# Embedding gather, two pairwise-interaction layers and a three-layer MLP head

A Trainium2 kernel in raw Bass, and a series of changes to it. Each change is traced through the code, then its result is given.

The kernel handles 512 samples in 16 chunks of 32: the GpSimd queue gathers embedding rows into `found`, and the sync queue, with one load on the scalar queue, rearranges them through `x_rows` into `x_parts` and `x_wide`. Layer 0 forms pair sums in `sums` on the tensor engine, squares them on the scalar engine, and contracts seven tiles per chunk into `acc0`, which `evict0` turns into `h` and `direct`. Layer 1 multiplies `h` by spread rows on the vector engine into a three-slot ring `z`; for four groups of each five, three of the four combinations of the high and low parts of weights and products are contracted into `acc1`, while group 2 of each five is contracted whole in fp32. Reductions fill `feat_a` and the first 64 rows of `feat_b`, and three MLP layers run over an `early` and a `late` column range, reusing parts of `z`, `sums`, `acc0` and `spread`. Each engine runs its own program, and explicit semaphores with cumulative counts are the ordering between engines and DMA queues.

## The inputs

The reference program's inputs, by name, type and shape:

~~~text
dense_ctx: float32 [512, 16]
ids: int32 [512, 39]
tbl_0: float32 [12500, 16]
tbl_1: float32 [12500, 16]
tbl_2: float32 [1000, 16]
tbl_3: float32 [12500, 16]
tbl_4: float32 [1000, 16]
tbl_5: float32 [125000, 16]
tbl_6: float32 [12500, 16]
tbl_7: float32 [1250, 16]
tbl_8: float32 [1250, 16]
tbl_9: float32 [12500, 16]
tbl_10: float32 [1250, 16]
tbl_11: float32 [125000, 16]
tbl_12: float32 [12500, 16]
tbl_13: float32 [1000, 16]
tbl_14: float32 [1250, 16]
tbl_15: float32 [1250, 16]
tbl_16: float32 [1250, 16]
tbl_17: float32 [12500, 16]
tbl_18: float32 [12500, 16]
tbl_19: float32 [125000, 16]
tbl_20: float32 [125000, 16]
tbl_21: float32 [1000, 16]
tbl_22: float32 [12500, 16]
tbl_23: float32 [12500, 16]
tbl_24: float32 [1000, 16]
tbl_25: float32 [1000, 16]
tbl_26: float32 [1250, 16]
tbl_27: float32 [125000, 16]
tbl_28: float32 [1250, 16]
tbl_29: float32 [1000, 16]
tbl_30: float32 [1250, 16]
tbl_31: float32 [1250, 16]
tbl_32: float32 [1250, 16]
tbl_33: float32 [1250, 16]
tbl_34: float32 [1000, 16]
tbl_35: float32 [125000, 16]
tbl_36: float32 [1000, 16]
tbl_37: float32 [1000, 16]
tbl_38: float32 [125000, 16]
W_top1: float32 [208, 512]
b_top1: float32 [512]
W_top2: float32 [512, 256]
b_top2: float32 [256]
W_top3: float32 [256, 1]
L0_rec_W0: float32 [1521, 128]
L0_rec_W1: float32 [2496, 128]
~~~

## The kernel

This version passes the check below.

~~~python
from contextlib import ExitStack
import numpy as np
import concourse.bass as bass
from concourse import mybir
ALU = mybir.AluOpType
ACT = mybir.ActivationFunctionType
AX = mybir.AxisListType
F32 = mybir.dt.float32
F32R = mybir.dt.float32r
I32 = mybir.dt.int32
U32 = mybir.dt.uint32
P = 128
B = 512
F = 39
D = 16
HALF = 64
CB = 32
N = CB * D
CHUNKS = B // CB
DENSE = 16
M1, M2 = 512, 256
STEP = 8
FR = F + 1
QUADS = 4
SLOTS = FR * CB // P
GW = SLOTS * D
T0 = 7
DUOS = [[0, 1], [2, 3], [4, 5], [6]]
ND = len(DUOS)
G = 5
T1 = G * QUADS
SPREAD = [0]
WIDE = [1, 2, 3, 4]
SPREAD_FROM = [0, 14, 16, 37]
WIDE_FROM = [[2, 6], [30, 33], [10, 18], [22, 26]]
WHOLE = 2
VT = (G - 1) * QUADS
VG = G - 1
RING = 3
RING0 = 2
BUFS = 3
def is_v(n):
    return n % G != WHOLE
def v_count(n):
    return n // G * VG + n % G + (n % G < WHOLE)
def slot1(g):
    return QUADS * (VG if g == WHOLE else g - (g > WHOLE))
def rows_of(f):
    return [2 * QUADS * (f - STEP * q) + 2 * q for q in range(QUADS) if 0 <= f - STEP * q < 2 * STEP]
def pairs():
    order = [(f, f) for f in range(F)] + [(i, j) for i in range(F) for j in range(i + 1, F)]
    return [order[P * t:P * t + P] for t in range(T0)]
def build(nc, ids, table, select, w0a, w0b, mix, w1, wt1, bt1, wt2, bt2, wt3, dense, out):
    with ExitStack() as ctx:
        def sb(name, shape, dt=F32):
            return ctx.enter_context(nc.sbuf_tensor(name, shape, dt))
        def ps(name, shape):
            return ctx.enter_context(nc.psum_tensor(name, shape, F32))
        def sem(name):
            return ctx.enter_context(nc.semaphore(name))
        ids_sb = sb("ids_sb", [P, 1 + CHUNKS, SLOTS], I32)
        rows_sb = sb("rows_sb", [P, CHUNKS, SLOTS], U32)
        found = sb("found", [P, BUFS, 3, GW])
        x_rows = nc.dram_tensor("x_rows", (BUFS, 3, FR, N), F32, kind="Internal")
        x_wide = sb("x_wide", [P, len(WIDE), QUADS * N])
        x_parts = sb("x_parts", [P, BUFS, N], F32R)
        select_sb = sb("select_sb", [P, T0 + len(SPREAD), P], F32R)
        w0 = sb("w0", [P, T0, P])
        mix_sb = sb("mix_sb", [P, T0, F])
        w1_sb = sb("w1_sb", [P, T1, P])
        w1_hi = sb("w1_hi", [P, VT, P], F32R)
        w1_lo = sb("w1_lo", [P, VT, P], F32R)
        squares = sb("squares", [P, RING0, 2, N])
        z = sb("z", [P, RING, QUADS, N])
        z_hi = sb("z_hi", [P, RING, QUADS, N], F32R)
        z_lo = sb("z_lo", [P, RING, QUADS, N], F32R)
        staging = z[:, :, :, :].rearrange("p r a n -> p (r a n)")
        select_in = staging[:, 0:(T0 + len(SPREAD)) * P]
        w0b_sb = staging[:, (T0 + len(SPREAD)) * P:(2 * T0 + len(SPREAD)) * P]
        h = sb("h", [P, 2, N])
        direct = sb("direct", [HALF, N])
        cur1 = sb("cur1", [P, N])
        feat_a = sb("feat_a", [P, B])
        feat_b = sb("feat_b", [HALF + DENSE, B])
        wt1a_sb = sb("wt1a_sb", [P, M1])
        wt1b_sb = sb("wt1b_sb", [HALF + DENSE, M1])
        wt2_sb = sb("wt2_sb", [P, M1 // P, M2])
        wt3_sb = sb("wt3_sb", [P, M2 // P])
        bt1_sb = sb("bt1_sb", [P, M1 // P])
        bt2_sb = sb("bt2_sb", [P, M2 // P])
        y_sb = sb("y_sb", [1, B])
        spread = ps("spread", [P, QUADS, N])
        sums = ps("sums", [P, 2, N])
        acc0 = ps("acc0", [P, N])
        acc1 = ps("acc1", [P, N])
        hid1 = [z[:, 2, m, :] for m in range(M1 // P)]
        hid2 = [z[:, 0, m, :] for m in range(M2 // P)]
        hid1_acc = [sums[:, 0, :], sums[:, 1, :], acc0[:, :], spread[:, 0, :]]
        hid2_acc = [spread[:, 1 + m, :] for m in range(M2 // P)]
        y_acc = spread[0:1, 3, :]
        early, late = slice(0, B - CB), slice(B - CB, B)
        ids_in = sem("ids_in")
        select_in_done = sem("select_in_done")
        w0_in = sem("w0_in")
        mix_in = sem("mix_in")
        w1_in = sem("w1_in")
        mlp_in = sem("mlp_in")
        rows_ready = sem("rows_ready")
        select_ready = sem("select_ready")
        w0_ready = sem("w0_ready")
        mixed = sem("mixed")
        w1_hi_ready = sem("w1_hi_ready")
        w1_lo_ready = sem("w1_lo_ready")
        gathered = [sem(f"gathered_{b}") for b in range(BUFS)]
        found_hi_done = sem("found_hi_done")
        found_lo_done = sem("found_lo_done")
        rows_out = [sem(f"rows_out_{b}") for b in range(BUFS)]
        placed = [sem(f"placed_{b}") for b in range(BUFS)]
        wide_in = [sem(f"wide_in_{i}") for i in range(len(WIDE))]
        summed = sem("summed")
        squared = sem("squared")
        contracted0 = sem("contracted0")
        h_ready = sem("h_ready")
        evicted0 = sem("evicted0")
        reduced0 = sem("reduced0")
        spread_done = sem("spread_done")
        multiplied = sem("multiplied")
        half_multiplied = sem("half_multiplied")
        hi_done = sem("hi_done")
        half_hi_done = sem("half_hi_done")
        lo_done = sem("lo_done")
        contracted1_hi = sem("contracted1_hi")
        contracted1 = sem("contracted1")
        evicted1 = sem("evicted1")
        reduced1 = sem("reduced1")
        hid1_done = sem("hid1_done")
        hid1_relu = sem("hid1_relu")
        hid2_done = sem("hid2_done")
        hid2_relu = sem("hid2_relu")
        y_done = sem("y_done")
        y_ready = sem("y_ready")
        out_done = sem("out_done")
        def uses(c):
            return c // BUFS + 1
        def place(queue, c, half):
            b = c % BUFS
            queue.wait_ge(rows_out[b], 16 * uses(c))
            start = x_rows[b, half, 0, 0:1]
            queue.dma_start(x_parts[half:P:2, b, :].bitcast(F32),
                            bass.AP(start.tensor, start.offset, [[N, 2 * STEP], [STEP * N, QUADS], [1, N]])
                            ).then_inc(placed[b], 16)
        block = ctx.enter_context(nc.Block())
        @block.sync
        def _(sp):
            def lay_out(c):
                b = c % BUFS
                sp.wait_ge(found_lo_done, c + 1)
                start = x_rows[b, 0, 0, 0:1]
                sp.dma_start(bass.AP(start.tensor, start.offset, [[GW, P], [FR * N, 3], [1, GW]]),
                             found[:, b, :, :]).then_inc(rows_out[b], 16)
            def widen(c, i):
                if c:
                    sp.wait_ge(multiplied, G * (c - 1) + WIDE[i] + 1)
                def spread_row(parts, t, f, count):
                    sp.dma_start(x_wide[parts, i, t * N:(t + count) * N],
                                 x_rows[c % BUFS, 2, f:f + count, :].rearrange("f n -> (f n)").unsqueeze(0)
                                 .to_broadcast([parts.stop - parts.start, count * N])).then_inc(wide_in[i], 16)
                middle, outer = WIDE_FROM[i]
                spread_row(slice(32, 96), 0, middle, QUADS)
                if WIDE[i] == WHOLE:
                    spread_row(slice(0, 32), 0, middle, 1)
                    spread_row(slice(0, 32), 1, outer + 1, QUADS - 1)
                else:
                    spread_row(slice(0, 32), 0, outer, QUADS)
                spread_row(slice(96, P), 0, outer, QUADS)
            def bring(c):
                if c >= BUFS:
                    sp.wait_ge(placed[c % BUFS], 32 * uses(c - BUFS))
                    sp.wait_ge(multiplied, G * (c - BUFS + 1))
                lay_out(c)
                if c >= BUFS:
                    sp.wait_ge(spread_done, len(SPREAD) * (c - BUFS + 1))
                    sp.wait_ge(summed, ND * (c - BUFS + 1))
                place(sp, c, 0)
                if c:
                    place(sp, c, 1)
            sp.dma_start(ids_sb[:, :, :], ids).then_inc(ids_in, 16)
            sp.dma_start(w1_sb[:, :, :], w1).then_inc(w1_in, 16)
            for dst, src in ((wt1a_sb[:, :], wt1[HALF:HALF + P, :]),
                             (wt1b_sb[0:HALF, :], wt1[0:HALF, :]),
                             (wt1b_sb[HALF:, :], wt1[HALF + P:, :]),
                             (wt2_sb[:, :, :], wt2), (wt3_sb[:, :], wt3), (bt1_sb[:, :], bt1),
                             (bt2_sb[:, :], bt2), (feat_b[HALF:, :], dense)):
                sp.dma_start(dst, src).then_inc(mlp_in, 16)
            bring(0)
            widen(0, 0)
            widen(0, 1)
            bring(1)
            widen(0, 2)
            widen(0, 3)
            widen(1, 0)
            widen(1, 1)
            bring(2)
            widen(1, 2)
            widen(1, 3)
            for c in range(1, CHUNKS - 1):
                if c + 2 < CHUNKS:
                    bring(c + 2)
                for i in range(len(WIDE)):
                    widen(c + 1, i)
            sp.wait_ge(y_ready, 1)
            sp.dma_start(out, y_sb[:, :]).then_inc(out_done, 16)
            sp.wait_ge(out_done, 16)
        @block.gpsimd
        def _(pool):
            for c in range(CHUNKS):
                b = c % BUFS
                if c < 2:
                    pool.wait_ge(rows_ready, c + 1)
                if c >= BUFS:
                    pool.wait_ge(rows_out[b], 16 * uses(c - BUFS))
                for s in range(SLOTS):
                    pool.indirect_dma_start(
                        out=found[:, b, 2, s * D:s * D + D], out_offset=None, in_=table,
                        in_offset=bass.IndirectOffsetOnAxis(ap=rows_sb[:, c, s:s + 1], axis=0)
                    ).then_inc(gathered[b], 16)
        @block.scalar
        def _(act):
            def split(c):
                b = c % BUFS
                act.wait_ge(gathered[b], 16 * SLOTS * uses(c))
                nc.scalar.activation(found[:, b, 0, :].bitcast(F32R), found[:, b, 2, :],
                                     ACT.Copy).then_inc(found_hi_done, 1)
            def square(q):
                n = len(DUOS[q % ND])
                rows = slice(0, P) if n == 2 else slice(HALF, P)
                act.wait_ge(summed, q + 1)
                if q >= RING0:
                    act.wait_ge(contracted0, q - RING0 + 1)
                nc.scalar.activation(squares[rows, q % RING0, 0:n, :], sums[rows, 0:n, :], ACT.Square).then_inc(squared, 1)
            def evict0(c):
                par = c % 2
                act.wait_ge(contracted0, ND * (c + 1))
                if c >= 2:
                    act.wait_ge(multiplied, G * (c - 1))
                nc.scalar.activation(h[0:HALF, par, :], acc0[0:HALF, :], ACT.Relu, scale=0.5).then_inc(h_ready, 1)
                nc.scalar.activation(h[HALF:P, par, :], acc0[0:HALF, :], ACT.Relu, scale=0.5).then_inc(h_ready, 1)
                if c:
                    act.wait_ge(reduced0, c)
                nc.scalar.activation(direct[:, :], acc0[HALF:P, :], ACT.Relu, scale=0.5).then_inc(evicted0, 1)
            def evict1(c):
                act.wait_ge(contracted1, G * (c + 1))
                if c:
                    act.wait_ge(reduced1, c)
                nc.scalar.activation(cur1[:, :], acc1[:, :], ACT.Relu).then_inc(evicted1, 1)
            def high_part(n):
                act.wait_ge(multiplied, n + 1)
                if n >= RING and is_v(n - RING):
                    act.wait_ge(lo_done, v_count(n - RING))
                    act.wait_ge(contracted1_hi, v_count(n - RING))
                nc.scalar.activation(z_hi[:, n % RING], z[:, n % RING], ACT.Copy).then_inc(hi_done, 1)
            def hid1_act(m, batch):
                if m == 0 and batch == early:
                    act.wait_ge(mlp_in, 16 * 8)
                    act.wait_ge(contracted1, G * CHUNKS - 2)
                act.wait_ge(hid1_done, m + 1 + (M1 // P if batch == late else 0))
                nc.scalar.activation(hid1[m][:, batch], hid1_acc[m][:, batch], ACT.Relu,
                                     bias=bt1_sb[:, m:m + 1]).then_inc(hid1_relu, 1)
            def hid2_act(m, batch):
                act.wait_ge(hid2_done, m + 1 + (M2 // P if batch == late else 0))
                nc.scalar.activation(hid2[m][:, batch], hid2_acc[m][:, batch], ACT.Relu,
                                     bias=bt2_sb[:, m:m + 1]).then_inc(hid2_relu, 1)
            act.wait_ge(ids_in, 16)
            act.dma_start(select_in, select).then_inc(select_in_done, 16)
            act.dma_start(w0[:, :, :], w0a).then_inc(w0_in, 16)
            act.dma_start(w0b_sb, w0b).then_inc(w0_in, 16)
            act.dma_start(mix_sb[:, :, :], mix).then_inc(mix_in, 16)
            act.wait_ge(select_in_done, 16)
            nc.scalar.activation(select_sb[:, :, :].rearrange("p t m -> p (t m)"), select_in,
                                 ACT.Copy).then_inc(select_ready, 1)
            act.wait_ge(w1_in, 16)
            nc.scalar.activation(w1_hi[:, :, :], w1_sb[:, 0:VT, :], ACT.Copy).then_inc(w1_hi_ready, 1)
            split(0)
            place(act, 0, 1)
            for d in range(ND):
                square(d)
            split(1)
            evict0(0)
            act.wait_ge(half_multiplied, 1)
            nc.scalar.activation(z_hi[:, 0, 0:2], z[:, 0, 0:2], ACT.Copy).then_inc(half_hi_done, 1)
            act.wait_ge(multiplied, 1)
            nc.scalar.activation(z_hi[:, 0, 2:], z[:, 0, 2:], ACT.Copy).then_inc(hi_done, 1)
            for c in range(CHUNKS):
                for g in range(G):
                    n = G * c + g
                    if g == 0 and c < 2:
                        square(ND * (c + 1))
                    if g == 0 and c:
                        evict1(c - 1)
                    if n == 0:
                        high_part(1)
                    if g == 0 and c < 2:
                        square(ND * (c + 1) + 1)
                    if g < 2 and c + 1 < CHUNKS:
                        square(ND * (c + 1) + 2 + g)
                    if g > 2 and 0 < c < CHUNKS - 2:
                        square(ND * (c + 2) + g - 3)
                    if 0 < n < G * CHUNKS - 1 and is_v(n + 1):
                        high_part(n + 1)
                    if g == 2 and c + 1 < CHUNKS:
                        evict0(c + 1)
                    if g == 1 and c + 2 < CHUNKS:
                        split(c + 2)
                    if c == CHUNKS - 1 and g > 2:
                        for m in [[0, 1], [2, 3]][g - 3]:
                            hid1_act(m, early)
            hid2_act(0, early)
            evict1(CHUNKS - 1)
            hid2_act(1, early)
            for m in range(M1 // P):
                hid1_act(m, late)
            for m in range(M2 // P):
                hid2_act(m, late)
            act.wait_ge(y_done, 2)
            nc.scalar.activation(y_sb[:, :], y_acc, ACT.Copy).then_inc(y_ready, 1)
        @block.vector
        def _(dve):
            def split(c):
                b = c % BUFS
                dve.wait_ge(found_hi_done, c + 1)
                nc.vector.tensor_tensor(found[:, b, 1, :].bitcast(F32R), found[:, b, 2, :], found[:, b, 0, :],
                                        ALU.subtract).then_inc(found_lo_done, 1)
            def multiply(n):
                c, g = n // G, n % G
                if g == 0:
                    dve.wait_ge(h_ready, 2 * (c + 1))
                if g in SPREAD:
                    dve.wait_ge(spread_done, len(SPREAD) * c + SPREAD.index(g) + 1)
                    x = spread[:, :, :]
                else:
                    dve.wait_ge(wide_in[WIDE.index(g)], 16 * (4 if g == WHOLE else 3) * (c + 1))
                    x = x_wide[:, WIDE.index(g), :].rearrange("p (t n) -> p t n", n=N)
                if n >= RING and is_v(n - RING):
                    dve.wait_ge(lo_done, v_count(n - RING))
                elif n >= RING:
                    dve.wait_ge(contracted1, n - RING + 1)
                nc.vector.tensor_tensor(z[:, n % RING], x,
                                        h[:, c % 2, :].unsqueeze(1).to_broadcast([P, QUADS, N]),
                                        ALU.mult).then_inc(multiplied, 1)
            def low_part(n):
                dve.wait_ge(hi_done, v_count(n))
                if n >= RING and is_v(n - RING):
                    dve.wait_ge(contracted1, n - RING + 1)
                nc.vector.tensor_tensor(z_lo[:, n % RING], z[:, n % RING], z_hi[:, n % RING],
                                        ALU.subtract).then_inc(lo_done, 1)
            def reduce0(c):
                dve.wait_ge(evicted0, c + 1)
                nc.vector.tensor_reduce(feat_b[0:HALF, c * CB:c * CB + CB],
                                        direct[:, :].rearrange("p (b d) -> p b d", d=D), AX.X,
                                        ALU.add).then_inc(reduced0, 1)
            def reduce1(c):
                dve.wait_ge(evicted1, c + 1)
                nc.vector.tensor_reduce(feat_a[:, c * CB:c * CB + CB],
                                        cur1[:, :].rearrange("p (b d) -> p b d", d=D), AX.X,
                                        ALU.add).then_inc(reduced1, 1)
            dve.wait_ge(ids_in, 16)
            nc.vector.tensor_tensor(rows_sb[:, 0, :], ids_sb[:, 1, :], ids_sb[:, 0, :], ALU.add).then_inc(rows_ready, 1)
            nc.vector.tensor_tensor(rows_sb[:, 1:, :], ids_sb[:, 2:, :],
                                    ids_sb[:, 0:1, :].to_broadcast([P, CHUNKS - 1, SLOTS]),
                                    ALU.add).then_inc(rows_ready, 1)
            dve.wait_ge(w0_in, 32)
            nc.vector.tensor_tensor(w0[:, :, :], w0[:, :, :], w0b_sb.rearrange("p (t m) -> p t m", m=P),
                                    ALU.add).then_inc(w0_ready, 1)
            dve.wait_ge(mixed, 1)
            nc.vector.tensor_copy(w0[0:F, 0, :], acc1[0:F, 0:P]).then_inc(w0_ready, 1)
            split(0)
            dve.wait_ge(w1_hi_ready, 1)
            nc.vector.tensor_tensor(w1_lo[:, :, :], w1_sb[:, 0:VT, :], w1_hi[:, :, :],
                                    ALU.subtract).then_inc(w1_lo_ready, 1)
            dve.wait_ge(select_ready, 1)
            split(1)
            dve.wait_ge(h_ready, 2)
            dve.wait_ge(spread_done, 1)
            nc.vector.tensor_tensor(z[:, 0, 0:2], spread[:, 0:2, :],
                                    h[:, 0, :].unsqueeze(1).to_broadcast([P, 2, N]), ALU.mult).then_inc(half_multiplied, 1)
            nc.vector.tensor_tensor(z[:, 0, 2:], spread[:, 2:, :],
                                    h[:, 0, :].unsqueeze(1).to_broadcast([P, 2, N]), ALU.mult).then_inc(multiplied, 1)
            for c in range(CHUNKS):
                for g in range(G):
                    n = G * c + g
                    if n + 1 < G * CHUNKS:
                        multiply(n + 1)
                    if n == 2:
                        split(2)
                    if is_v(n):
                        low_part(n)
                    if n == 0:
                        reduce0(0)
                    if g == 1 and 0 < c < CHUNKS - 2:
                        split(c + 2)
                    if g == 1 and c:
                        reduce1(c - 1)
                    if g == G - 1 and c + 1 < CHUNKS:
                        reduce0(c + 1)
            reduce1(CHUNKS - 1)
        @block.tensor
        def _(pe):
            def add_up(q):
                c = q // ND
                if q % ND == 0:
                    pe.wait_ge(placed[c % BUFS], 32 * uses(c))
                if q:
                    pe.wait_ge(squared, q)
                for a, t in enumerate(DUOS[q % ND]):
                    last = nc.tensor.matmul(sums[:, a, :], select_sb[:, t, :], x_parts[:, c % BUFS, :],
                                            start=True, stop=True)
                last.then_inc(summed, 1)
            def keep_busy(acc, count):
                for _ in range(count):
                    nc.tensor.matmul(acc[:, :], select_sb[:, 0, :],
                                     select_sb[:, 0:N // P, :].rearrange("p t m -> p (t m)"), start=True, stop=True)
            def contract0(q):
                c, d = q // ND, q % ND
                if d == 0 and c:
                    pe.wait_ge(evicted0, c)
                pe.wait_ge(squared, q + 1)
                rows = slice(0, P) if d < ND - 1 else slice(HALF, P)
                for a, t in enumerate(DUOS[d]):
                    last = nc.tensor.matmul(acc0[:, :], w0[rows, t, :], squares[rows, q % RING0, a, :],
                                            start=(t == 0), stop=(t == T0 - 1))
                last.then_inc(contracted0, 1)
            def spread_out(n):
                c, i = n // G, SPREAD.index(n % G)
                if i:
                    pe.wait_ge(multiplied, G * c + SPREAD[i - 1] + 1)
                elif c:
                    pe.wait_ge(multiplied, G * (c - 1) + SPREAD[-1] + 1)
                for q in range(QUADS):
                    rows = slice(32 * q, 32 * q + 32)
                    last = nc.tensor.matmul(spread[:, q, :], select_sb[rows, T0 + i, :], x_parts[rows, c % BUFS, :],
                                            start=True, stop=True)
                last.then_inc(spread_done, 1)
            def contract1_hi(n):
                c, g, r = n // G, n % G, n % RING
                if g == 0 and c:
                    pe.wait_ge(evicted1, c)
                pe.wait_ge(*((hi_done, v_count(n)) if n else (half_hi_done, 1)))
                for a in range(QUADS):
                    t = slot1(g) + a
                    if n == 0 and a == 2:
                        pe.wait_ge(hi_done, 1)
                    nc.tensor.matmul(acc1[:, :], w1_hi[:, t, :], z_hi[:, r, a, :], start=(t == 0), stop=False)
                    last = nc.tensor.matmul(acc1[:, :], w1_lo[:, t, :], z_hi[:, r, a, :], start=False, stop=False)
                last.then_inc(contracted1_hi, 1)
            def contract1_lo(n):
                g, r = n % G, n % RING
                pe.wait_ge(lo_done, v_count(n))
                for a in range(QUADS):
                    last = nc.tensor.matmul(acc1[:, :], w1_hi[:, slot1(g) + a, :], z_lo[:, r, a, :],
                                            start=False, stop=(g == G - 1 and a == QUADS - 1))
                last.then_inc(contracted1, 1)
            def contract1_whole(n, beside):
                r = n % RING
                pe.wait_ge(multiplied, n + 1)
                nc.tensor.matmul(acc1[:, :], w1_sb[0:HALF, VT, :], z[0:HALF, r, 0, :], start=False, stop=False)
                if beside is not None:
                    contract0(beside)
                for a in range(1, QUADS):
                    last = nc.tensor.matmul(acc1[:, :], w1_sb[:, VT + a, :], z[:, r, a, :],
                                            start=False, stop=False)
                last.then_inc(contracted1, 1)
            def hid1_of(m, batch):
                cols = slice(m * P, m * P + P)
                if m == 0 and batch == early:
                    pe.wait_ge(mlp_in, 16 * 8)
                    pe.wait_ge(reduced0, CHUNKS)
                    pe.wait_ge(reduced1, CHUNKS - 1)
                    pe.wait_ge(squared, ND * CHUNKS)
                if m == 2 and batch == early:
                    pe.wait_ge(evicted0, CHUNKS)
                if m == 3 and batch == early:
                    pe.wait_ge(multiplied, G * CHUNKS)
                if batch == late:
                    pe.wait_ge(hid1_relu, m + 1)
                nc.tensor.matmul(hid1_acc[m][:, batch], wt1b_sb[:, cols], feat_b[:, batch],
                                 start=True, stop=False)
                nc.tensor.matmul(hid1_acc[m][:, batch], wt1a_sb[:, cols], feat_a[:, batch],
                                 start=False, stop=True).then_inc(hid1_done, 1)
            def hid2_of(m, batch):
                if batch == late:
                    pe.wait_ge(hid2_relu, m + 1)
                for k in range(M1 // P):
                    if m == 0:
                        pe.wait_ge(hid1_relu, k + 1 + (M1 // P if batch == late else 0))
                    last = nc.tensor.matmul(hid2_acc[m][:, batch], wt2_sb[:, k, m * P:m * P + P], hid1[k][:, batch],
                                            start=(k == 0), stop=(k == M1 // P - 1))
                last.then_inc(hid2_done, 1)
            def y_of(batch):
                for k in range(M2 // P):
                    pe.wait_ge(hid2_relu, k + 1 + (M2 // P if batch == late else 0))
                    last = nc.tensor.matmul(y_acc[:, batch], wt3_sb[:, k:k + 1], hid2[k][:, batch],
                                            start=(k == 0), stop=(k == M2 // P - 1))
                last.then_inc(y_done, 1)
            pe.wait_ge(w0_ready, 1)
            pe.wait_ge(mix_in, 16)
            for t in range(T0):
                last = nc.tensor.matmul(acc1[0:F, 0:P], mix_sb[:, t, :], w0[:, t, :],
                                        start=(t == 0), stop=(t == T0 - 1))
            last.then_inc(mixed, 1)
            pe.wait_ge(select_ready, 1)
            keep_busy(acc0, 36)
            add_up(0)
            spread_out(0)
            pe.wait_ge(w0_ready, 2)
            for d in range(ND):
                if d + 1 < ND:
                    add_up(d + 1)
                contract0(d)
            keep_busy(acc1, 14)
            pe.wait_ge(w1_in, 16)
            pe.wait_ge(w1_lo_ready, 1)
            add_up(ND)
            contract1_hi(0)
            add_up(ND + 1)
            contract0(ND)
            contract1_lo(0)
            contract1_hi(1)
            add_up(ND + 2)
            contract0(ND + 1)
            contract1_lo(1)
            add_up(ND + 3)
            contract0(ND + 2)
            contract1_whole(2, ND + 3)
            spread_out(G)
            contract1_hi(3)
            contract1_lo(3)
            contract1_hi(4)
            for c in range(1, CHUNKS):
                for g in range(G):
                    n = G * c + g
                    if n == G:
                        add_up(2 * ND)
                    if g == 0:
                        contract1_lo(n - 1)
                    if n == G:
                        add_up(2 * ND + 1)
                        contract0(2 * ND)
                    if (n + 2) % G in SPREAD and n + 2 < G * CHUNKS:
                        spread_out(n + 2)
                    if g < 2 and c + 1 < CHUNKS:
                        add_up(ND * (c + 1) + 2 + g)
                        contract0(ND * (c + 1) + 1 + g)
                    if g > 2 and c + 2 < CHUNKS:
                        add_up(ND * (c + 2) + g - 3)
                    if g == G - 1 and c + 2 < CHUNKS:
                        contract0(ND * (c + 2))
                    if c == CHUNKS - 1 and g >= 2:
                        for m in [[0], [1], [2, 3]][g - 2]:
                            hid1_of(m, early)
                    if g and is_v(n - 1):
                        contract1_lo(n - 1)
                    if n and is_v(n):
                        contract1_hi(n)
                    elif n:
                        contract1_whole(n, ND * (c + 1) + ND - 1 if c + 1 < CHUNKS else None)
            hid2_of(0, early)
            contract1_lo(G * CHUNKS - 1)
            hid2_of(1, early)
            pe.wait_ge(reduced1, CHUNKS)
            for m in range(M1 // P):
                hid1_of(m, late)
            y_of(early)
            for m in range(M2 // P):
                hid2_of(m, late)
            y_of(late)
def layout(inputs):
    ids = np.ascontiguousarray(inputs["ids"]).astype(np.int32)
    tables = [np.ascontiguousarray(inputs[f"tbl_{f}"]) for f in range(F)]
    fields = list(range(F)) + [F - 1]
    starts = np.cumsum([0] + [t.shape[0] for t in tables])[fields].astype(np.int32)
    by_slot = np.zeros((P, 1 + CHUNKS, SLOTS), np.int32)
    by_slot[:, 0] = np.repeat(starts, CB).reshape(P, SLOTS)
    for c in range(CHUNKS):
        by_slot[:, 1 + c] = ids[c * CB:c * CB + CB, fields].T.reshape(P, SLOTS)
    from_w0 = np.asarray(inputs["L0_rec_W0"]).reshape(F, F, P)
    w0a, w0b = np.zeros((2, T0 * P, P), np.float32)
    select = np.zeros((P, T0 + len(SPREAD), P), np.float32)
    mix = np.zeros((T0 * P, F), np.float32)
    for t, tile_pairs in enumerate(pairs()):
        for r, (i, j) in enumerate(tile_pairs, HALF if t == T0 - 1 else 0):
            w0a[t * P + r] = from_w0[i, j]
            if i != j:
                w0b[t * P + r] = from_w0[j, i]
            for f in (i, j):
                row = rows_of(f)[0]
                select[row:row + 2, t, r] = 1.0
                mix[t * P + r, f] = -1.0 if i != j else 2.0
    w1 = np.zeros((P, T1, P), np.float32)
    from_w1 = np.asarray(inputs["L0_rec_W1"]).reshape(F, HALF, P)
    for i, g in enumerate(SPREAD):
        for q in range(QUADS):
            for a in range(2):
                f = SPREAD_FROM[q] + 2 * i + a
                row = [r for r in rows_of(f) if r // 32 == q][0]
                select[row:row + 2, T0 + i, HALF * a:HALF * a + HALF] = 1.0
                w1[HALF * a:HALF * a + HALF, slot1(g) + q] = from_w1[f]
    for i, g in enumerate(WIDE):
        middle, outer = WIDE_FROM[i]
        for k in range(QUADS):
            first = g == WHOLE and k == 0
            for p in range(HALF if first else P):
                f = (middle if first or 32 <= p < 96 else outer) + k
                w1[p, slot1(g) + k] = from_w1[f, p % HALF]
    def by_tile(a):
        return np.ascontiguousarray(a.reshape(T0, P, -1).transpose(1, 0, 2))
    return {
        "ids": by_slot,
        "table": np.concatenate(tables),
        "select": select.reshape(P, (T0 + len(SPREAD)) * P),
        "w0a": by_tile(w0a),
        "w0b": by_tile(w0b).reshape(P, T0 * P),
        "mix": by_tile(mix),
        "w1": w1,
        "wt1": np.asarray(inputs["W_top1"]),
        "bt1": np.ascontiguousarray(np.asarray(inputs["b_top1"]).reshape(M1 // P, P).T),
        "wt2": np.ascontiguousarray(np.asarray(inputs["W_top2"]).reshape(M1 // P, P, M2).transpose(1, 0, 2)),
        "bt2": np.ascontiguousarray(np.asarray(inputs["b_top2"]).reshape(M2 // P, P).T),
        "wt3": np.ascontiguousarray(np.asarray(inputs["W_top3"]).reshape(M2 // P, P).T),
        "dense": np.ascontiguousarray(np.asarray(inputs["dense_ctx"]).T),
    }
def kernel(**inputs):
    import concourse.bacc as bacc
    from concourse.bass_utils import run_bass_kernel_spmd
    nc = bacc.Bacc("TRN2", target_bir_lowering=False, num_devices=1)
    arrays, args = {}, []
    for name, a in layout(inputs).items():
        arrays[f"in_{name}_dram"] = a
        args.append(nc.dram_tensor(f"in_{name}_dram", a.shape, mybir.dt.from_np(a.dtype), kind="ExternalInput").ap())
    args.append(nc.dram_tensor("out_0_dram", (1, B), F32, kind="ExternalOutput").ap())
    build(nc, *args)
    got = run_bass_kernel_spmd(nc, [arrays], core_ids=[0]).results[0]["out_0_dram"]
    return got.reshape(B, 1)
~~~

## The check

Each version is built for the chip and then run in the instruction-level simulator with its race detector on. The run must end, and the outputs must be finite and agree with the reference within bounds. A version can fail by a data race (a PSUM bank conflict among them), a semaphore race, a deadlock, NaN or inf, wrong values, a read of memory that it has not written, or a refusal by the build. The simulator fills memory that was never written with NaN and refuses most reads of bytes that still belong to an earlier tile.

## Change 1, to the kernel above

~~~diff
--- before.py
+++ after.py
@@ -185,13 +185,9 @@
                 if c:
                     place(sp, c, 1)
             sp.dma_start(ids_sb[:, :, :], ids).then_inc(ids_in, 16)
+            sp.dma_start(w0[:, :, :], w0a).then_inc(w0_in, 16)
+            sp.dma_start(w0b_sb, w0b).then_inc(w0_in, 16)
             sp.dma_start(w1_sb[:, :, :], w1).then_inc(w1_in, 16)
-            for dst, src in ((wt1a_sb[:, :], wt1[HALF:HALF + P, :]),
-                             (wt1b_sb[0:HALF, :], wt1[0:HALF, :]),
-                             (wt1b_sb[HALF:, :], wt1[HALF + P:, :]),
-                             (wt2_sb[:, :, :], wt2), (wt3_sb[:, :], wt3), (bt1_sb[:, :], bt1),
-                             (bt2_sb[:, :], bt2), (feat_b[HALF:, :], dense)):
-                sp.dma_start(dst, src).then_inc(mlp_in, 16)
             bring(0)
             widen(0, 0)
             widen(0, 1)
@@ -203,6 +199,12 @@
             bring(2)
             widen(1, 2)
             widen(1, 3)
+            for dst, src in ((wt1a_sb[:, :], wt1[HALF:HALF + P, :]),
+                             (wt1b_sb[0:HALF, :], wt1[0:HALF, :]),
+                             (wt1b_sb[HALF:, :], wt1[HALF + P:, :]),
+                             (wt2_sb[:, :, :], wt2), (wt3_sb[:, :], wt3), (bt1_sb[:, :], bt1),
+                             (bt2_sb[:, :], bt2), (feat_b[HALF:, :], dense)):
+                sp.dma_start(dst, src).then_inc(mlp_in, 16)
             for c in range(1, CHUNKS - 1):
                 if c + 2 < CHUNKS:
                     bring(c + 2)
@@ -244,7 +246,8 @@
                 if c >= 2:
                     act.wait_ge(multiplied, G * (c - 1))
                 nc.scalar.activation(h[0:HALF, par, :], acc0[0:HALF, :], ACT.Relu, scale=0.5).then_inc(h_ready, 1)
-                nc.scalar.activation(h[HALF:P, par, :], acc0[0:HALF, :], ACT.Relu, scale=0.5).then_inc(h_ready, 1)
+                if c:
+                    nc.scalar.activation(h[HALF:P, par, :], acc0[0:HALF, :], ACT.Relu, scale=0.5).then_inc(h_ready, 1)
                 if c:
                     act.wait_ge(reduced0, c)
                 nc.scalar.activation(direct[:, :], acc0[HALF:P, :], ACT.Relu, scale=0.5).then_inc(evicted0, 1)
@@ -272,8 +275,6 @@
                                      bias=bt2_sb[:, m:m + 1]).then_inc(hid2_relu, 1)
             act.wait_ge(ids_in, 16)
             act.dma_start(select_in, select).then_inc(select_in_done, 16)
-            act.dma_start(w0[:, :, :], w0a).then_inc(w0_in, 16)
-            act.dma_start(w0b_sb, w0b).then_inc(w0_in, 16)
             act.dma_start(mix_sb[:, :, :], mix).then_inc(mix_in, 16)
             act.wait_ge(select_in_done, 16)
             nc.scalar.activation(select_sb[:, :, :].rearrange("p t m -> p (t m)"), select_in,
@@ -379,6 +380,8 @@
                                     ALU.subtract).then_inc(w1_lo_ready, 1)
             dve.wait_ge(select_ready, 1)
             split(1)
+            dve.wait_ge(contracted0, ND)
+            nc.vector.tensor_scalar(h[HALF:P, 0, :], acc0[0:HALF, :], 0.5, 0.0, ALU.mult, ALU.max).then_inc(h_ready, 1)
             dve.wait_ge(h_ready, 2)
             dve.wait_ge(spread_done, 1)
             nc.vector.tensor_tensor(z[:, 0, 0:2], spread[:, 0:2, :],
@@ -388,20 +391,22 @@
             for c in range(CHUNKS):
                 for g in range(G):
                     n = G * c + g
+                    if g == G - 1 and 0 < c < CHUNKS - 1:
+                        reduce0(c + 1)
+                        reduce1(c - 1)
                     if n + 1 < G * CHUNKS:
                         multiply(n + 1)
-                    if n == 2:
-                        split(2)
                     if is_v(n):
                         low_part(n)
-                    if n == 0:
+                    if n == 2:
                         reduce0(0)
+                        split(2)
+                    if n == G + 1:
+                        reduce0(1)
                     if g == 1 and 0 < c < CHUNKS - 2:
                         split(c + 2)
-                    if g == 1 and c:
+                    if g == 1 and c == CHUNKS - 1:
                         reduce1(c - 1)
-                    if g == G - 1 and c + 1 < CHUNKS:
-                        reduce0(c + 1)
             reduce1(CHUNKS - 1)
         @block.tensor
         def _(pe):
@@ -501,14 +506,15 @@
                     last = nc.tensor.matmul(y_acc[:, batch], wt3_sb[:, k:k + 1], hid2[k][:, batch],
                                             start=(k == 0), stop=(k == M2 // P - 1))
                 last.then_inc(y_done, 1)
+            pe.wait_ge(select_ready, 1)
             pe.wait_ge(w0_ready, 1)
             pe.wait_ge(mix_in, 16)
             for t in range(T0):
                 last = nc.tensor.matmul(acc1[0:F, 0:P], mix_sb[:, t, :], w0[:, t, :],
                                         start=(t == 0), stop=(t == T0 - 1))
             last.then_inc(mixed, 1)
-            pe.wait_ge(select_ready, 1)
-            keep_busy(acc0, 36)
+            pe.wait_ge(found_hi_done, 1)
+            keep_busy(acc0, 21)
             add_up(0)
             spread_out(0)
             pe.wait_ge(w0_ready, 2)
~~~

The change reorders several loads, reductions and tensor-engine waits, and has the vector engine, instead of the scalar engine, write `h[HALF:P, 0, :]` for the first chunk straight from `acc0`. Two things are to be checked: whether the vector engine's read of `acc0` is ordered against the scalar and tensor engines' accesses to that bank, and whether `h_ready`, raised by two engines, reaches 2 only once both halves are written.

`dve.wait_ge(contracted0, ND)` and the wait in `evict0(0)` on the scalar engine both open at 4. The vector engine then reads `acc0[0:HALF, :]` for `h[HALF:P, 0, :]`, and the scalar engine reads the same 64 partitions of that one bank for `h[0:HALF, par, :]`. The first scalar wait on anything the vector engine raises after its read is `half_multiplied`, which stands behind `evict0(0)`. The other way, `found_hi_done` at 2 comes from the scalar `split(1)`, ahead of `evict0(0)`. Nothing orders the two reads. The Trainium skill's page "PSUM — Partial Sum Buffer" says two engines in one bank and quadrant collide, reads included.

Against the tensor engine the read is ordered: `contract0(ND)` follows `contract1_hi(0)`, whose `half_hi_done` needs `half_multiplied`, raised after the vector engine's `h_ready` wait.

In the first chunk each engine adds 1 to `h_ready`. The scalar engine cannot add again before `half_multiplied`, so 2 does mean both halves. The unordered reads of `acc0` can collide and corrupt `h`.

Verdict: it fails with a data race.

Result: the version failed with a data race.

~~~text
PsumBankConflict: PSUM bank conflict (core 0): Activation READ(acc0) and the earlier DVE READ(acc0) both use PSUM bank 6, partitions 0-31, and nothing orders them: the earlier instruction is DVE instruction #8 and engine Activation is only synchronized with DVE instructions through #5. Two engines may not access one 2048-byte PSUM bank within the same 32-partition quadrant at the same time, reads included and whether or not their bytes overlap (here partitions 0-63 on DVE and 0-63 on Activation): the bank is one single-ported RAM per partition and the hardware does not arbitrate. On trn2 the NEFF runs to completion and NRT reports TRAINIUM_NC_ERROR_TYPE_PSUM_COLLISION (NRT_EXEC_COMPLETED_WITH_ERR, code 1004), a colliding read can return corrupted data and a colliding Activation or DVE write is mostly dropped; measured for every pairing of a PE write, an Activation read or write and a DVE read or write in one block, clean across quadrants and across banks. Order the two with a semaphore wait, or put them on different banks. (neuron-cc's scheduler fences such pairs, in a pass concourse does not run; Tile serializes the accesses to each PSUM bank.)
[cut]
~~~

## Change 2, to the kernel above

~~~diff
--- before.py
+++ after.py
@@ -185,13 +185,9 @@
                 if c:
                     place(sp, c, 1)
             sp.dma_start(ids_sb[:, :, :], ids).then_inc(ids_in, 16)
+            sp.dma_start(w0[:, :, :], w0a).then_inc(w0_in, 16)
+            sp.dma_start(w0b_sb, w0b).then_inc(w0_in, 16)
             sp.dma_start(w1_sb[:, :, :], w1).then_inc(w1_in, 16)
-            for dst, src in ((wt1a_sb[:, :], wt1[HALF:HALF + P, :]),
-                             (wt1b_sb[0:HALF, :], wt1[0:HALF, :]),
-                             (wt1b_sb[HALF:, :], wt1[HALF + P:, :]),
-                             (wt2_sb[:, :, :], wt2), (wt3_sb[:, :], wt3), (bt1_sb[:, :], bt1),
-                             (bt2_sb[:, :], bt2), (feat_b[HALF:, :], dense)):
-                sp.dma_start(dst, src).then_inc(mlp_in, 16)
             bring(0)
             widen(0, 0)
             widen(0, 1)
@@ -203,6 +199,12 @@
             bring(2)
             widen(1, 2)
             widen(1, 3)
+            for dst, src in ((wt1a_sb[:, :], wt1[HALF:HALF + P, :]),
+                             (wt1b_sb[0:HALF, :], wt1[0:HALF, :]),
+                             (wt1b_sb[HALF:, :], wt1[HALF + P:, :]),
+                             (wt2_sb[:, :, :], wt2), (wt3_sb[:, :], wt3), (bt1_sb[:, :], bt1),
+                             (bt2_sb[:, :], bt2), (feat_b[HALF:, :], dense)):
+                sp.dma_start(dst, src).then_inc(mlp_in, 16)
             for c in range(1, CHUNKS - 1):
                 if c + 2 < CHUNKS:
                     bring(c + 2)
@@ -272,8 +274,6 @@
                                      bias=bt2_sb[:, m:m + 1]).then_inc(hid2_relu, 1)
             act.wait_ge(ids_in, 16)
             act.dma_start(select_in, select).then_inc(select_in_done, 16)
-            act.dma_start(w0[:, :, :], w0a).then_inc(w0_in, 16)
-            act.dma_start(w0b_sb, w0b).then_inc(w0_in, 16)
             act.dma_start(mix_sb[:, :, :], mix).then_inc(mix_in, 16)
             act.wait_ge(select_in_done, 16)
             nc.scalar.activation(select_sb[:, :, :].rearrange("p t m -> p (t m)"), select_in,
@@ -388,20 +388,22 @@
             for c in range(CHUNKS):
                 for g in range(G):
                     n = G * c + g
+                    if g == G - 1 and 0 < c < CHUNKS - 1:
+                        reduce0(c + 1)
+                        reduce1(c - 1)
                     if n + 1 < G * CHUNKS:
                         multiply(n + 1)
-                    if n == 2:
-                        split(2)
                     if is_v(n):
                         low_part(n)
-                    if n == 0:
+                    if n == 2:
                         reduce0(0)
+                        split(2)
+                    if n == G + 1:
+                        reduce0(1)
                     if g == 1 and 0 < c < CHUNKS - 2:
                         split(c + 2)
-                    if g == 1 and c:
+                    if g == 1 and c == CHUNKS - 1:
                         reduce1(c - 1)
-                    if g == G - 1 and c + 1 < CHUNKS:
-                        reduce0(c + 1)
             reduce1(CHUNKS - 1)
         @block.tensor
         def _(pe):
@@ -501,14 +503,15 @@
                     last = nc.tensor.matmul(y_acc[:, batch], wt3_sb[:, k:k + 1], hid2[k][:, batch],
                                             start=(k == 0), stop=(k == M2 // P - 1))
                 last.then_inc(y_done, 1)
+            pe.wait_ge(select_ready, 1)
             pe.wait_ge(w0_ready, 1)
             pe.wait_ge(mix_in, 16)
             for t in range(T0):
                 last = nc.tensor.matmul(acc1[0:F, 0:P], mix_sb[:, t, :], w0[:, t, :],
                                         start=(t == 0), stop=(t == T0 - 1))
             last.then_inc(mixed, 1)
-            pe.wait_ge(select_ready, 1)
-            keep_busy(acc0, 36)
+            pe.wait_ge(found_hi_done, 1)
+            keep_busy(acc0, 21)
             add_up(0)
             spread_out(0)
             pe.wait_ge(w0_ready, 2)
~~~

The change moves the `w0` and `w0b_sb` loads to the sync queue, issues the MLP loads later, reorders `reduce0` and `reduce1` on the vector engine, and changes the waits before `keep_busy`. Two things are to be checked: whether each moved `reduce0` and `reduce1` can run without a circular wait through `evict0` and `evict1`, and whether `found_hi_done` can reach 1 without anything queued behind the tensor engine's wait.

`evict0(c + 1)` sits in scalar step 5c + 2 and needs `reduced0` at c + 1. For c of 2 and more that is `reduce0(c)`, at the head of vector step 5c - 1; `reduce0(0)` and `reduce0(1)` run in steps 2 and 6 and need `evict0(0)` and `evict0(1)`, from the scalar prologue and step 2. In return `reduce0(c + 1)`, in step 5c + 4, needs `evict0(c + 1)`, hence the contraction beside `contract1_whole` of n = 5c + 2, which waits for `multiplied` at 5c + 3; step 5c + 1 issued that multiply. `evict1(c - 1)` in scalar step 5c needs `low_part(5c - 1)` and `reduce1(c - 2)`, both in or before vector step 5c - 1. `reduce1(c - 1)` comes in step 5c + 4, or step 76 for `reduce1(14)`. No wait closes a circle.

`found_hi_done` is raised by the scalar `split(0)`, behind `select_in_done`, `w1_in` and `gathered[0]` at 160. The gathers need `rows_ready` at 1, the vector engine's first add after `ids_in`. None of these needs the tensor engine, and `mixed`, which the vector engine awaits later, is raised ahead of the new wait.

Verdict: it passes the check.

Result: the version passed the check.

## Change 3, to the kernel above

~~~diff
--- before.py
+++ after.py
@@ -479,7 +479,7 @@
                 if m == 2 and batch == early:
                     pe.wait_ge(evicted0, CHUNKS)
                 if m == 3 and batch == early:
-                    pe.wait_ge(multiplied, G * CHUNKS)
+                    pe.wait_ge(multiplied, G * (CHUNKS - 1) + SPREAD[-1] + 1)
                 if batch == late:
                     pe.wait_ge(hid1_relu, m + 1)
                 nc.tensor.matmul(hid1_acc[m][:, batch], wt1b_sb[:, cols], feat_b[:, batch],
~~~

The change lowers the count of `multiplied` for which `hid1_of(3, early)` waits, from that of the last multiply to that of the last chunk's `SPREAD` multiply. Two things are to be checked: whether every read of `spread` by `multiply` has ended at the new count, and whether the parts of `z` that `hid1` and `hid2` reuse stay protected by other waits.

`multiply(n)` reads `spread` only where `g in SPREAD`, that is g = 0; the other groups read `x_wide`. The last such n is 75, and each multiply adds 1 to `multiplied` on the vector engine's strict FIFO. The new count is 5 * 15 + 0 + 1 = 76, reached when `multiply(75)` has ended. `spread_out` is bounded by `n + 2 < G * CHUNKS`, so its last call is also for 75. From there only the MLP uses the four banks of `spread`: `hid1_acc[3]`, `hid2_acc` and `y_acc`.

`hid1` lies in `z[:, 2]`, whose last ring use is n = 77. `hid1_act(0, early)` waits for `contracted1` at 78, which follows `contract1_whole(77)`, itself behind `multiplied` at 78. `hid2` lies in `z[:, 0]`, last used by n = 78. `hid2_of(0, early)` stands on the tensor engine behind `contract1_lo(78)`, which waits for `lo_done` at 63. `low_part(78)` raises that after `hi_done` at 63, so both readers have ended before `hid2_act` writes. `multiply(79)` writes slot 1, which neither layer reuses.

Verdict: it passes the check.

Result: the version passed the check.

## Change 4, on top of change 3

~~~diff
--- before.py
+++ after.py
@@ -93,12 +93,13 @@
         sums = ps("sums", [P, 2, N])
         acc0 = ps("acc0", [P, N])
         acc1 = ps("acc1", [P, N])
-        hid1 = [z[:, 2, m, :] for m in range(M1 // P)]
-        hid2 = [z[:, 0, m, :] for m in range(M2 // P)]
+        hid1_sb = sb("hid1_sb", [P, M1 // P, B])
+        hid1 = [hid1_sb[:, m, :] for m in range(M1 // P)]
+        hid2 = [z[:, 2, m, :] for m in range(M2 // P)]
         hid1_acc = [sums[:, 0, :], sums[:, 1, :], acc0[:, :], spread[:, 0, :]]
         hid2_acc = [spread[:, 1 + m, :] for m in range(M2 // P)]
         y_acc = spread[0:1, 3, :]
-        early, late = slice(0, B - CB), slice(B - CB, B)
+        early, late = slice(0, B - 2 * CB), slice(B - 2 * CB, B)
         ids_in = sem("ids_in")
         select_in_done = sem("select_in_done")
         w0_in = sem("w0_in")
@@ -262,7 +263,6 @@
             def hid1_act(m, batch):
                 if m == 0 and batch == early:
                     act.wait_ge(mlp_in, 16 * 8)
-                    act.wait_ge(contracted1, G * CHUNKS - 2)
                 act.wait_ge(hid1_done, m + 1 + (M1 // P if batch == late else 0))
                 nc.scalar.activation(hid1[m][:, batch], hid1_acc[m][:, batch], ACT.Relu,
                                      bias=bt1_sb[:, m:m + 1]).then_inc(hid1_relu, 1)
@@ -311,12 +311,11 @@
                         evict0(c + 1)
                     if g == 1 and c + 2 < CHUNKS:
                         split(c + 2)
-                    if c == CHUNKS - 1 and g > 2:
-                        for m in [[0, 1], [2, 3]][g - 3]:
-                            hid1_act(m, early)
-            hid2_act(0, early)
+                    if c == CHUNKS - 1 and g < M1 // P:
+                        hid1_act(g, early)
+            for m in range(M2 // P):
+                hid2_act(m, early)
             evict1(CHUNKS - 1)
-            hid2_act(1, early)
             for m in range(M1 // P):
                 hid1_act(m, late)
             for m in range(M2 // P):
@@ -473,8 +472,8 @@
                 cols = slice(m * P, m * P + P)
                 if m == 0 and batch == early:
                     pe.wait_ge(mlp_in, 16 * 8)
-                    pe.wait_ge(reduced0, CHUNKS)
-                    pe.wait_ge(reduced1, CHUNKS - 1)
+                    pe.wait_ge(reduced0, CHUNKS - 2)
+                    pe.wait_ge(reduced1, CHUNKS - 2)
                     pe.wait_ge(squared, ND * CHUNKS)
                 if m == 2 and batch == early:
                     pe.wait_ge(evicted0, CHUNKS)
@@ -554,22 +553,24 @@
                         add_up(ND * (c + 2) + g - 3)
                     if g == G - 1 and c + 2 < CHUNKS:
                         contract0(ND * (c + 2))
-                    if c == CHUNKS - 1 and g >= 2:
-                        for m in [[0], [1], [2, 3]][g - 2]:
+                    if n >= G * (CHUNKS - 1) - 1:
+                        m = n - G * (CHUNKS - 1) + 1
+                        if m < M1 // P:
                             hid1_of(m, early)
+                        else:
+                            hid2_of(m - M1 // P, early)
                     if g and is_v(n - 1):
                         contract1_lo(n - 1)
                     if n and is_v(n):
                         contract1_hi(n)
                     elif n:
                         contract1_whole(n, ND * (c + 1) + ND - 1 if c + 1 < CHUNKS else None)
-            hid2_of(0, early)
             contract1_lo(G * CHUNKS - 1)
-            hid2_of(1, early)
+            y_of(early)
+            pe.wait_ge(reduced0, CHUNKS)
             pe.wait_ge(reduced1, CHUNKS)
             for m in range(M1 // P):
                 hid1_of(m, late)
-            y_of(early)
             for m in range(M2 // P):
                 hid2_of(m, late)
             y_of(late)
~~~

The change gives `hid1` its own buffer, moves `hid2` to `z[:, 2]`, leaves two chunks to `late`, and interleaves the early MLP layers with the last contractions. Two things are to be checked: whether the tensor engine's `hid1_relu` waits inside the loop can be met without work queued behind them, and whether all ring uses of `z[:, 2]` have ended before `hid2_act` writes it.

The tensor engine runs `hid1_of(0)` to `hid1_of(3)` at n = 74 to 77 and `hid2_of(0)` at n = 78, which needs `hid1_relu` at 4. The scalar engine raises the fourth count in its step 78, behind `high_part(79)`. That needs `multiplied` at 80, and `lo_done` and `contracted1_hi` at `v_count(76)` = 62. `contract1_hi(76)` was issued at n = 76. `low_part(76)` needs `contract1_lo(73)`, issued at n = 74. `multiply(79)` needs that `lo_done` and `wide_in[3]`, whose last loads wait for `multiplied` at 75, and `reduce1(14)` ahead of it needs `evict1(14)`, behind `contract1_lo(74)` at n = 75. Everything awaited is issued before n = 78, so the wait is met.

`hid2` is now `z[:, 2]`, whose last ring use is n = 77. `multiply(77)` waited for `lo_done` at 60, so the parts of n = 74 were taken. Product 77 is read only by `contract1_whole(77)`, which waits for `multiplied` at 78 and is issued before `hid2_of(0)`. Matmuls complete in program order (the Trainium skill, "TensorE: Matmul & The Clock Gate"), so `hid2_done` at 1, awaited by `hid2_act`, follows both.

Verdict: it passes the check.

Result: the version passed the check.

## Change 5, on top of change 2

~~~diff
--- before.py
+++ after.py
@@ -39,6 +39,8 @@
 RING = 3
 RING0 = 2
 BUFS = 3
+def tiles0(q):
+    return q // ND * T0 + q % ND * 2
 def is_v(n):
     return n % G != WHOLE
 def v_count(n):
@@ -180,7 +182,7 @@
                 lay_out(c)
                 if c >= BUFS:
                     sp.wait_ge(spread_done, len(SPREAD) * (c - BUFS + 1))
-                    sp.wait_ge(summed, ND * (c - BUFS + 1))
+                    sp.wait_ge(summed, T0 * (c - BUFS + 1))
                 place(sp, c, 0)
                 if c:
                     place(sp, c, 1)
@@ -236,13 +238,20 @@
             def square(q):
                 n = len(DUOS[q % ND])
                 rows = slice(0, P) if n == 2 else slice(HALF, P)
-                act.wait_ge(summed, q + 1)
+                act.wait_ge(summed, tiles0(q + 1))
                 if q >= RING0:
-                    act.wait_ge(contracted0, q - RING0 + 1)
-                nc.scalar.activation(squares[rows, q % RING0, 0:n, :], sums[rows, 0:n, :], ACT.Square).then_inc(squared, 1)
+                    act.wait_ge(contracted0, tiles0(q - RING0 + 1))
+                nc.scalar.activation(squares[rows, q % RING0, 0:n, :], sums[rows, 0:n, :], ACT.Square).then_inc(squared, n)
+            def square_tile(t):
+                rows = slice(0, P) if t < T0 - 1 else slice(HALF, P)
+                act.wait_ge(summed, t + 1)
+                if t >= 2 * RING0:
+                    act.wait_ge(contracted0, t - 2 * RING0 + 1)
+                nc.scalar.activation(squares[rows, t // 2 % RING0, t % 2, :], sums[rows, t % 2, :],
+                                     ACT.Square).then_inc(squared, 1)
             def evict0(c):
                 par = c % 2
-                act.wait_ge(contracted0, ND * (c + 1))
+                act.wait_ge(contracted0, T0 * (c + 1))
                 if c >= 2:
                     act.wait_ge(multiplied, G * (c - 1))
                 nc.scalar.activation(h[0:HALF, par, :], acc0[0:HALF, :], ACT.Relu, scale=0.5).then_inc(h_ready, 1)
@@ -282,8 +291,8 @@
             nc.scalar.activation(w1_hi[:, :, :], w1_sb[:, 0:VT, :], ACT.Copy).then_inc(w1_hi_ready, 1)
             split(0)
             place(act, 0, 1)
-            for d in range(ND):
-                square(d)
+            for t in range(T0):
+                square_tile(t)
             split(1)
             evict0(0)
             act.wait_ge(half_multiplied, 1)
@@ -411,12 +420,23 @@
                 c = q // ND
                 if q % ND == 0:
                     pe.wait_ge(placed[c % BUFS], 32 * uses(c))
-                if q:
-                    pe.wait_ge(squared, q)
+                pe.wait_ge(squared, tiles0(q))
                 for a, t in enumerate(DUOS[q % ND]):
                     last = nc.tensor.matmul(sums[:, a, :], select_sb[:, t, :], x_parts[:, c % BUFS, :],
                                             start=True, stop=True)
-                last.then_inc(summed, 1)
+                last.then_inc(summed, len(DUOS[q % ND]))
+            def add_up_tile(t):
+                if t == 0:
+                    pe.wait_ge(placed[0], 32)
+                if t >= 2:
+                    pe.wait_ge(squared, t - 1)
+                nc.tensor.matmul(sums[:, t % 2, :], select_sb[:, t, :], x_parts[:, 0, :],
+                                 start=True, stop=True).then_inc(summed, 1)
+            def contract0_tile(t):
+                pe.wait_ge(squared, t + 1)
+                rows = slice(0, P) if t < T0 - 1 else slice(HALF, P)
+                nc.tensor.matmul(acc0[:, :], w0[rows, t, :], squares[rows, t // 2 % RING0, t % 2, :],
+                                 start=(t == 0), stop=(t == T0 - 1)).then_inc(contracted0, 1)
             def keep_busy(acc, count):
                 for _ in range(count):
                     nc.tensor.matmul(acc[:, :], select_sb[:, 0, :],
@@ -430,7 +450,7 @@
                 for a, t in enumerate(DUOS[d]):
                     last = nc.tensor.matmul(acc0[:, :], w0[rows, t, :], squares[rows, q % RING0, a, :],
                                             start=(t == 0), stop=(t == T0 - 1))
-                last.then_inc(contracted0, 1)
+                last.then_inc(contracted0, len(DUOS[d]))
             def spread_out(n):
                 c, i = n // G, SPREAD.index(n % G)
                 if i:
@@ -477,7 +497,7 @@
                     pe.wait_ge(mlp_in, 16 * 8)
                     pe.wait_ge(reduced0, CHUNKS)
                     pe.wait_ge(reduced1, CHUNKS - 1)
-                    pe.wait_ge(squared, ND * CHUNKS)
+                    pe.wait_ge(squared, T0 * CHUNKS)
                 if m == 2 and batch == early:
                     pe.wait_ge(evicted0, CHUNKS)
                 if m == 3 and batch == early:
@@ -512,13 +532,14 @@
             last.then_inc(mixed, 1)
             pe.wait_ge(found_hi_done, 1)
             keep_busy(acc0, 21)
-            add_up(0)
+            add_up_tile(0)
+            add_up_tile(1)
             spread_out(0)
             pe.wait_ge(w0_ready, 2)
-            for d in range(ND):
-                if d + 1 < ND:
-                    add_up(d + 1)
-                contract0(d)
+            for t in range(T0):
+                if t + 2 < T0:
+                    add_up_tile(t + 2)
+                contract0_tile(t)
             keep_busy(acc1, 14)
             pe.wait_ge(w1_in, 16)
             pe.wait_ge(w1_lo_ready, 1)
~~~

The change counts `summed`, `squared` and `contracted0` in tiles instead of duos, and runs the first chunk's sums, squares and contractions tile by tile. Two things are to be checked: whether `square_tile` writes a slot of `squares` only after its previous tile was contracted, and whether the wait on `squared` in `contract0`, with the waits ahead of it, covers every tile that `contract0` reads.

`square_tile(t)` writes slot `t // 2 % RING0`, half `t % 2`, so a place is reused every four tiles. For t of 4 and more it waits for `contracted0` at t - 3, raised by `contract0_tile(t - 4)`, the previous user. The reuse in the first chunk is ordered.

`contract0(q)` still waits for `squared` at q + 1, while `squared` now counts tiles and duo q is complete at `tiles0(q + 1)`. In the second chunk the waits of `add_up` ahead of it help: `add_up(5)`, `add_up(6)` and `add_up(7)` wait for 9, 11 and 13, exactly what `contract0(4)`, `contract0(5)` and `contract0(6)` need. `contract0(7)`, inside `contract1_whole(2, ND + 3)`, needs 14. Its own wait is for 8, long met, and 13 is all that stands ahead; `multiplied` at 3 says nothing of squares.

The 14th count comes from `square(7)`, which waits for `summed` at 14 and `contracted0` at 11. The latter covers contractions through `contract0(5)` only. So `square(7)`'s write of `squares[HALF:P, 1, 0, :]` and `contract0(7)`'s read are unordered, and the read can take the stale tile of duo 5.

Verdict: it fails with a data race.

Result: the version failed with a data race.

~~~text
RaceCondition: Single-core race (core 0)
WRITE(squares) without proper synchronization with prior op READ(squares) which is PE instruction #99, but this WRITE is only synchronized with PE instructions through #95.
Prior Instruction I-2283 :  PE Matmult wait:S[squared]>=8 out=[dt.float32@acc0_set:[[512, 128], [1, 512]]] in=[dt.float32@squares_set+132096:[[2048, 64], [1, 512]], dt.float32@w0_set+58112:[[896, 64], [1, 128]]] start_tensor_calc=False stop_tensor_calc=True tile_size=(64, 128) tile_position=(64, 0)  update:S[contracted0]++1
Current Instruction I-1031 : ACT Activation wait:S[contracted0]>=11 out=[dt.float32@squares_set+132096:[[2048, 64], [1, 512]]] in=[dt.float32@sums_set+65536:[[1024, 64], [1, 512]], 0, 1, 0] func=ActivationFunctionType.Square  update:S[squared]++1
~~~
